# A change to a kernel

A Trainium2 kernel in Tile. Each change is traced through the code before it is run; then its result is given, and at the end why.

## The inputs

From the reference program:

~~~python
kernel_name = 'mk_decoder_postln_d1_seqx_r4_27f9b8'
~~~

The reference program's inputs, by name, type and shape:

~~~text
x: float32 [2, 1024, 256]
ctx_1024: float32 [2, 77, 256]
L0_attn_Wq: float32 [256, 1024]
L0_attn_Wk: float32 [256, 1024]
L0_attn_Wv: float32 [256, 1024]
L0_attn_Wo: float32 [1024, 256]
L0_attn_bo: float32 [256]
L0_xattn_w_q: float32 [256, 1024]
L0_xattn_w_k: float32 [256, 1024]
L0_xattn_w_v: float32 [256, 1024]
L0_xattn_w_o: float32 [1024, 256]
L0_ffn_w_r: float32 [256, 1]
L0_ffn_b_r: float32 [1]
L0_ffn_W1: float32 [256, 1024]
L0_ffn_b1: float32 [1024]
L0_ffn_W2: float32 [1024, 256]
L0_ffn_b2: float32 [256]
~~~

## The kernel

This version passes the check below. Parts that the changes do not touch are left out, as marked.

~~~python
from contextlib import ExitStack
import concourse.bass as bass
import concourse.tile as tile
from concourse import mybir
from concourse._compat import with_exitstack
from concourse.masks import make_causal_mask, make_identity, make_upper_triangular
F32 = mybir.dt.float32
U32 = mybir.dt.uint32
AF = mybir.ActivationFunctionType
ALU = mybir.AluOpType
AX = mybir.AxisListType
PSUM = bass.MemoryType.PSUM
DRAM = bass.MemoryType.DRAM
P, R32 = 128, 32
B, T, C = 2, 1024, 256
H, D = 16, 64
INNER = H * D
S = 77
FF = 1024
NT = T // P
NC = C // P
NP = INNER // P
NF = FF // P
NB = 512
KEEP = T // 2
SCALE = D**-0.5
EPS = 1e-5
MASKED = -1e30
@with_exitstack
def decoder_layer(
# ... lines 31 to 42 left out
    L0_xattn_w_o,
    L0_ffn_w_r,
    L0_ffn_b_r,
    L0_ffn_W1,
    L0_ffn_b1,
    L0_ffn_W2,
    L0_ffn_b2,
    rope_cos,
    rope_sin,
    out,
):
    nc = tc.nc
    V, A, G, TE = nc.vector, nc.scalar, nc.gpsimd, nc.tensor
    const = ctx.enter_context(tc.tile_pool(name="const", bufs=1))
    xpool = ctx.enter_context(tc.tile_pool(name="x", bufs=2))
    work = ctx.enter_context(tc.tile_pool(name="work", bufs=2))
    small = ctx.enter_context(tc.tile_pool(name="small", bufs=4))
    dram = ctx.enter_context(tc.tile_pool(name="dram", bufs=2, space=DRAM))
    turn = [0]
    def evacuate(dst, src):
        turn[0] ^= 1
        if turn[0]:
            V.tensor_copy(dst, src)
        else:
            A.copy(dst, src)
    ident = const.tile([P, P], F32)
    make_identity(nc, ident)
    causal = const.tile([P, P], F32)
    make_causal_mask(nc, causal, MASKED)
    neg_half = const.tile([P, 1], F32)
    G.memset(neg_half, -0.5)
    ones = const.tile([P, P], F32)
    G.memset(ones, 1.0)
    earlier = const.tile([P, P], F32)
    make_upper_triangular(nc, earlier, diag=False)
    place = const.tile([P, NT], F32)
    G.iota(place, [[P, NT]], 0, 1, allow_small_or_imprecise_dtypes=True)
    def load_wide(w, tag):
        t = wpool.tile([P, NC, INNER], F32, tag=tag, name=f"w_{tag}")
        nc.sync.dma_start(t, w.rearrange("(c p) n -> p c n", p=P))
        return t
    def load_tall(w):
        t = wpool.tile([P, NP, C], F32, tag="tall", name="w_tall")
        nc.sync.dma_start(t, w.rearrange("(c p) n -> p c n", p=P))
        return t
    def transposed_tile(dst, src, i, pool):
        pt = pool.tile([P, NC, P], F32, tag="t", name="pt_x")
        for c in range(NC):
            TE.transpose(pt[:, c, :], src[:, i, c * P : (c + 1) * P], ident)
        evacuate(dst[:, :, i * P : (i + 1) * P], pt)
    def layernorm(dst, y):
        st = small.tile([P, 6], F32, tag="st", name="st")
        V.bn_stats(st, y)
        mv = small.tile([P, 2], F32, tag="mv", name="mv", bufs=8)
        V.bn_aggr(mv, st)
        ve = small.tile([P, 1], F32, tag="ve", name="ve", bufs=8)
        V.tensor_scalar(ve, mv[:, 1:2], EPS, None, ALU.add)
        rs = small.tile([P, 1], F32, tag="rs", name="rs", bufs=8)
        G.tensor_tensor(rs, ve, neg_half, ALU.pow)
        return lambda: V.tensor_scalar(dst, y, mv[:, 0:1], rs, ALU.subtract, ALU.mult)
    def project_tile(attn_t, cols, w, pool, tag):
        po = pool.tile([P, C], F32, tag=tag, name="po_proj")
        for c in range(NP):
            TE.matmul(po, attn_t[:, c, cols], w[:, c, :], start=(c == 0), stop=(c == NP - 1))
        return po
    bo = const.tile([P, C], F32)
    b2 = const.tile([P, C], F32)
    b_r = const.tile([P, 1], F32)
    b1 = const.tile([P, NF], F32)
    w_r = const.tile([P, C], F32)
    cx = const.tile([S, B, C], F32)
    keys = [(b, hp) for b in range(B) for hp in range(NP)]
    groups = [(3, 1, 0), (4, 2), (5,), (6,), (7,)]
    K4 = T // R32
    early = ctx.enter_context(ExitStack())
    e1 = early.enter_context(tc.tile_pool(name="early1", bufs=1, side="right"))
    e2 = early.enter_context(tc.tile_pool(name="early2", bufs=2, side="right"))
    with (
        tc.tile_pool(name="self2", bufs=2) as s2,
        tc.tile_pool(name="self1", bufs=1) as s1,
        tc.tile_pool(name="ps_s", bufs=2, space=PSUM) as ps_s,
        tc.tile_pool(name="ring", bufs=4, space=PSUM) as ring,
    ):
        cx_t = e1.tile([P, NC, B, S], F32, name="cxT")
        cos = e1.tile([P, T], F32, tag="cos", name="cos")
        sin = e1.tile([P, T], F32, tag="sin", name="sin")
        fence = s1.tile([P, T], F32, name="fence")
        G.memset(fence[:, : T - P], 0.0)
        G.tensor_copy(fence[:, T - P :], causal)
        wo = s1.tile([P, NP, C], F32, name="wo")
        p_t = s1.tile([P, (NT + 1) * NT, P], F32, name="pT")
        attn_d = [dram.tile([NP, P, T], F32, tag="attn", name="attn_d") for _ in range(B)]
        x_ts = {}
        xs = [xpool.tile([P, NT, C + 1], F32, tag="x", name="x_0")]
        def load(t, src):
            return lambda: nc.sync.dma_start(t, src)
        def load_next(h):
            if h == 0:
                xs.append(xpool.tile([P, NT, C + 1], F32, tag="x", name="x_1"))
                G.iota(xs[1][:, :, C], [[P, NT]], T, 1, allow_small_or_imprecise_dtypes=True)
            t = slice(h * NT // 2, (h + 1) * NT // 2)
            nc.sync.dma_start(xs[1][:, t, :C], x[1].rearrange("(t p) c -> p t c", p=P)[:, t, :])
        outward = L0_attn_Wo.rearrange("(c p) n -> p c n", p=P)
        later = {
            0: [lambda: load_next(0)],
            1: [lambda: load_next(1)],
            2: [load(bo, L0_attn_bo.partition_broadcast(P))],
            3: [load(b2, L0_ffn_b2.partition_broadcast(P)), load(b_r, L0_ffn_b_r.partition_broadcast(P))],
            4: [
                load(w_r, L0_ffn_w_r.rearrange("c o -> (o c)").partition_broadcast(P)),
                load(b1, L0_ffn_b1.rearrange("(f p) -> p f", p=P)), load(cx, ctx_1024.rearrange("b s c -> s b c")),
            ],
            5: [load(wo[:, : NP // 2, :], outward[:, : NP // 2, :])],
            6: [load(wo[:, NP // 2 :, :], outward[:, NP // 2 :, :])],
        }
        NH = NT // 2
        def turn_x(b, first, last, pool=None):
            for i in range(first, last, 2):
                if i % NH == 0:
                    x_ts[b, i // NH] = e1.tile([P, NC, NB], F32, tag="xT", name=f"xT_{b}", bufs=3)
                pt = ring.tile([P, NC, 2, P], F32, tag="t", name="pt_x")
                for k in range(2):
                    for c in range(NC):
                        TE.transpose(pt[:, c, k, :], xs[b][:, i + k, c * P : (c + 1) * P], ident)
                keep = lambda pt=pt, i=i: A.copy(
                    x_ts[b, i // NH][:, :, i % NH * P : (i % NH + 2) * P], pt.rearrange("p c k q -> p c (k q)")
                )
                if b == 0 and i >= NH:
                    kept_later.append(keep)
                elif b == 0 and i == 0:
                    V.tensor_copy(x_ts[0, 0][:, :, : 2 * P], pt.rearrange("p c k q -> p c (k q)"))
                else:
                    keep()
        kept_later = []
        gate, final = [], []
        after = mybir.DependencyInfo(mybir.DependencyClass.Sync, mybir.DependencyReason.DATA)
        def begin(dst, src):
            ins = nc.sync.dma_start(dst, src)
            if gate:
                tc.add_manual_dep(ins.ins, gate.pop().ins.name, after, reason="the outputs' instructions come first")
        swapped = lambda t: t.rearrange("(h two) i n -> h two (i n)", two=2)
        pieces = [2, 1, 13, 13, 11, 10, 11, 12, 13, 12, 8, 9, 8, 8, 9, 0]
        left = [pieces[0]]
        def split(first, last, most):
            n = 4 if most == 4 and left[0] >= 8 else 2
            if left[0] < n - 1 or last - first < n * P:
                return [slice(first, last)]
            left[0] -= n - 1
            step = -(-(last - first) // n // P) * P
            return [slice(m, min(m + step, last)) for m in range(first, last, step)]
        def fill(n):
            t = ring.tile([P, NB], F32, tag="t", name="unread")
            for _ in range(n):
                TE.matmul(t, ident, ident.unsqueeze(1).to_broadcast([P, NB // P, P]), start=True, stop=True)
        class Pair:
            def __init__(self, n):
                self.n, (self.b, self.hp) = n, keys[n]
                self.pp, self.raw, self.turned, self.p, self.spans = {}, {}, {}, {}, {}
                self.w = self.kq = self.v = self.out = None
            def weights(self):
                if self.w is not None:
                    return
                self.w = e2.tile([P, NC, 3, P], F32, tag="w", name="w_pair")
                cols = slice(self.hp * P, (self.hp + 1) * P)
                for i, w in enumerate((L0_attn_Wk, L0_attn_Wq, L0_attn_Wv)):
                    begin(self.w[:, :, i, :], w.rearrange("(c p) n -> p c n", p=P)[:, :, cols])
            def project(self, of, n):
                if self.kq is None:
                    self.kq = s2.tile([P, 2, T], F32, tag="kq", name="kq")
                pp = self.pp[of, n] = ring.tile([P, NB], F32, tag="t", name="pp_kq")
                for cols in split(0, NB, 4):
                    for c in range(NC):
                        TE.matmul(
                            pp[:, cols], self.w[:, c, "kq".index(of), :], x_ts[self.b, n][:, c, cols],
                            start=(c == 0), stop=(c == NC - 1),
                        )
            def evacuated(self, of, n):
                if n not in self.raw:
                    self.raw[n] = e2.tile([P, 2, NB], F32, tag="raw", name="raw")
                A.copy(self.raw[n][:, "kq".index(of), :], self.pp[of, n])
            def swap(self, n):
                self.turned[n] = e2.tile([P, 2, NB], F32, tag="turned", name="turned")
                src, dst = swapped(self.raw[n]), swapped(self.turned[n])
                for i in range(2):
                    begin(dst[:, i, :], src[:, 1 - i, :])
            def twice(self, table, n):
                return table[:, n * NB : (n + 1) * NB].unsqueeze(1).to_broadcast([P, 2, NB])
            def cosine(self, n, E=G):
                E.tensor_tensor(self.kq[:, :, n * NB : (n + 1) * NB], self.raw[n], self.twice(cos, n), ALU.mult)
            def sine(self, n, E=G):
                E.tensor_tensor(self.turned[n], self.turned[n], self.twice(sin, n), ALU.mult)
            def rotated(self, n, E=G):
                dst = self.kq[:, :, n * NB : (n + 1) * NB]
                E.tensor_tensor(dst, dst, self.turned[n], ALU.add)
            def values(self, n):
                pv = self.pp["v", n] = ring.tile([P, NT // 2, P], F32, tag="t", name="pp_v")
                for i in range(NT // 2):
                    toks = slice(i * P, (i + 1) * P)
                    for c in range(NC):
                        TE.matmul(
                            pv[:, i, :], x_ts[self.b, 2 * n // NT][:, c, toks], self.w[:, c, 2, :],
                            start=(c == 0), stop=(c == NC - 1),
                        )
            def kept(self, n):
                if self.v is None:
                    self.v = e1.tile([P, NT, P], F32, tag="v", name="v")
                    self.v_d = dram.tile([4, R32, NT * P], F32, tag="v", name="v_d")
                A.copy(self.v[:, n : n + NT // 2, :], self.pp["v", n])
            def spread(self):
                begin(self.v_d.rearrange("r k e -> (r k) e"), self.v.rearrange("p n d -> p (n d)"))
            def copies(self):
                self.v4 = s1.tile([P, K4, P], F32, tag="v4", name="v4")
                for r in range(4):
                    (nc.scalar, nc.sync)[r % 2].dma_start(
                        self.v4[r * R32 : (r + 1) * R32, :, :].rearrange("k (c n) d -> k c (n d)", c=4),
                        self.v_d.rearrange("c k e -> k c e"),
                    )
            def scores(self, g):
                if g == 0:
                    self.sums = small.tile([P, 2, NT], F32, tag="sums", name="sums")
                spans, at = [], 0
                self.ps = [ps_s.tile([P, T], F32, tag="s", name="ps_scores") for _ in range(2)]
                for t in groups[g]:
                    end = at + (t + 1) * P
                    spans.append((t, slice(at, end)))
                    m = at
                    while m < end:
                        e = min(m - m % NB + NB, end)
                        for cols in split(m, e, 2):
                            for j in range(2):
                                rows = slice(j * D, (j + 1) * D)
                                TE.matmul(
                                    self.ps[j][:, cols], self.kq[rows, 1, t * P : (t + 1) * P],
                                    self.kq[rows, 0, cols.start - at : cols.stop - at], start=True, stop=True,
                                )
                        m = e
                    at = end
                self.spans[g] = spans
            def least(self, g, j):
                p = self.p[g, j] = s2.tile([P, T], F32, tag="p", name="p", bufs=5)
                neg = self.p[g, j, 0] = small.tile([P, len(groups[g])], F32, tag="neg", name="neg", bufs=6)
                for i, (t, span) in enumerate(self.spans[g]):
                    V.tensor_tensor_reduce(
                        p[:, span], self.ps[j][:, span], fence[:, T - (t + 1) * P :],
                        -SCALE, -MASKED, ALU.add, ALU.min, neg[:, i : i + 1],
                    )
            def exponentials(self, g, j):
                p, neg = self.p[g, j], self.p[g, j, 0]
                for i, (t, span) in enumerate(self.spans[g]):
                    A.activation(
                        p[:, span], p[:, span], AF.Exp, bias=neg[:, i : i + 1], scale=-1.0,
                        accum_out=self.sums[:, j, t : t + 1],
                    )
            def turn(self, g, j):
                for t, span in self.spans[g]:
                    first = (t, NT * (t + 1))[j]
                    step = (NT, 1)[j]
                    V.transpose(
                        p_t[:, first : first + t * step + 1 : step, :],
                        self.p[g, j][:, span].rearrange("p (n k) -> p n k", k=P),
                    )
            def sums_row(self):
                self.pr = ring.tile([2 * NT, P], F32, tag="t", name="pr_sums")
                TE.transpose(self.pr, self.sums.rearrange("p j t -> p (j t)"), ident)
            def inverse(self):
                self.inv = small.tile([2 * NT, P], F32, tag="inv", name="inv", bufs=2)
                V.reciprocal(self.inv, self.pr)
            def flat(self):
                self.inv_d = dram.tile([2, NT * P], F32, tag="inv", name="inv_d")
                begin(self.inv_d.rearrange("j (t q) -> (j t) q", q=P), self.inv)
            def along(self):
                self.over = s1.tile([P, NT, P], F32, tag="over", name="over")
                for j in range(2):
                    begin(
                        self.over[j * D : (j + 1) * D, :, :].rearrange("p t q -> p (t q)"),
                        self.inv_d[j, :].partition_broadcast(D),
                    )
            def output(self, n):
                if n == 0:
                    self.po = [ring.tile([P, NT, R32], F32, tag="t", name="po_self") for _ in range(4)]
                for k in range(4):
                    for j in range(2):
                        first = (NT * n + n, NT * (n + 1) + n)[j]
                        step = (1, NT)[j]
                        last = first + (NT - 1 - n) * step + 1
                        for r in range(k if n == NT - 1 else 0, 4):
                            rows = slice(r * R32, (r + 1) * R32)
                            ins = TE.matmul(
                                self.po[r][j * D : (j + 1) * D, n:, :],
                                self.v4[rows, NT * k + n, j * D : (j + 1) * D],
                                p_t[rows, first:last:step, k * R32 : (k + 1) * R32],
                                start=(n == 0 and k == 0), stop=(n == NT - 1 and k == r),
                            )
                if n in (1, NT - 1) and self.n < len(keys) - 1:
                    gate[:] = [ins]
                elif n == NT - 1:
                    final[:] = [ins]
            def gathered(self, r):
                if self.out is None:
                    self.out = s2.tile([P, NT, P], F32, tag="out", name="out_pair")
                A.copy(self.out[:, :, r * R32 : (r + 1) * R32], self.po[r])
            def gathered_scaled(self, r):
                if self.out is None:
                    self.out = s2.tile([P, NT, P], F32, tag="out", name="out_pair")
                span = slice(r * R32, (r + 1) * R32)
                V.tensor_tensor(self.out[:, :, span], self.po[r], self.over[:, :, span], ALU.mult)
            def scaled(self):
                G.tensor_tensor(self.out, self.out, self.over, ALU.mult)
            def store(self):
                begin(
                    attn_d[self.b][self.hp], self.out.rearrange("p t q -> p (t q)")
                )
        class Closing:
            def __init__(self, b, i):
                self.b, self.i, self.y = b, i, None
            def load(self):
                i, n = self.i, 1
                if self.b == 0:
                    self.n, at = NP, s2.tile([P, NP, P], F32, tag="at", name="attnT")
                else:
                    self.n, n = NP - 2, (2, 0, 2, 0, 1, 1, 2, 0)[i]
                    if n == 0:
                        self.at = closings[1][i - 1].whole[:, :, P:]
                        return
                    if n == 2:
                        at = s2.tile([P, 2, T], F32, tag="kq", name="attnT").rearrange("p i (c t) -> p (i c) t", t=2 * P)
                    else:
                        at = s2.tile([P, NP, P], F32, tag="at", name="attnT")
                self.whole, self.at = at, at[:, :, :P]
                if (self.b, i) == (1, 2):
                    gate[:] = final
                begin(
                    at[:, : self.n, :],
                    attn_d[self.b].rearrange("c p t -> p c t")[:, : self.n, i * P : (i + n) * P],
                )
            def project(self):
                self.xb = work.tile([P, C], F32, tag="xb", name="xb", bufs=6)
                G.tensor_tensor(self.xb, xs[self.b][:, self.i, :C], bo, ALU.add)
                if (self.b, self.i) == (0, NT - 1):
                    self.po = ps_s.tile([P, T], F32, tag="s", name="po_proj")[:, :C]
                else:
                    self.po = ring.tile([P, C], F32, tag="t", name="po_proj")
                for c in range(NP):
                    of = self.at[:, c, :] if c < self.n else pairs[c - NP].out[:, self.i, :]
                    TE.matmul(self.po, of, wo[:, c, :], start=(c == 0), stop=(c == NP - 1))
            def keep(self):
                self.y = work.tile([P, C], F32, tag="y", name="y", bufs=6)
                A.copy(self.y, self.po)
                self.po = self.y
            def norm(self):
                if self.y is None:
                    self.y = work.tile([P, C], F32, tag="y", name="y", bufs=6)
                V.tensor_tensor(self.y, self.po, self.xb, ALU.add)
                self.finish = layernorm(xs[self.b][:, self.i, :C], self.y)
        steps = [
            ("Eq0", 1), ("Ek0", 1), ("Ev4", 1), ("Eq1", 1), ("a0", 0), ("R40", -1), ("S0", 0), ("T00", 0), ("T01", 0),
            ("s1", 0), ("V0", -1), ("a1", 0), ("V1", -1), ("d0", 1), ("B", -2), ("S1", 0), ("V2", -1), ("T10", 0),
            ("V3", -1), ("V4", -1), ("T11", 0), ("S2", 0), ("X00", 0), ("V5", -1), ("R00", 0), ("X01", 0), ("R01", 0),
            ("c0", 1), ("Z", -15), ("X11", 0), ("T20", 0), ("V6", -1), ("T21", 0), ("V7", -1), ("w", 1), ("X10", 0),
            ("X20", 0), ("O1", -1), ("S3", 0), ("R10", 0), ("O0", -1), ("R11", 0), ("Q", -1), ("s0", 1), ("O3", -1),
            ("T31", 0), ("l", 0), ("C", 0), ("O2", -1), ("X31", 0), ("Pk1", 1), ("T30", 0), ("I", -1), ("Pv0", 2),
            ("X30", 0), ("M", -2), ("R20", 0), ("Ek1", 1), ("d1", 1), ("R31", 0), ("Ev0", 2), ("D", -1), ("S4", 0),
            ("R30", 0), ("Pq1", 2), ("L", 3), ("W", -2), ("A", 0), ("c1", 1), ("X21", 0), ("Pq0", 2), ("T41", 0),
            ("Pk0", 2), ("X41", 0), ("T40", 0), ("R21", 0), ("R41", 0), ("X40", 0), ("Pv4", 2),
        ]
        pairs = [Pair(n) for n in range(len(keys))]
        acts = {
            "P": lambda a, x: a.values(int(x[1])) if x[0] == "v" else a.project(x[0], int(x[1])),
            "E": lambda a, x: a.kept(int(x[1])) if x[0] == "v" else a.evacuated(x[0], int(x[1])),
            "d": lambda a, x: a.swap(int(x)),
            "c": lambda a, x: a.cosine(int(x)),
# ... lines 414 to 419 left out
            "T": lambda a, x: a.least(int(x[0]), int(x[1])),
# ... lines 421 to 431 left out
        opening = """
            1L 0Pk0 0Ek0 0Pq0 0Eq0 0H 0h 0Pq1 0c0 0d0 0s0 0a0 0Pk1 0Pv4 0Pv0 0Eq1 0S0 0Ek1 0Ev0 1Pk1 0T00 0d1 0Ev4 0T01
            1Pq1 0X00 0c1 0s1 0X01 1Eq1 1Ek1 1Pv0 0a1 0S1 2L 0R00 0w 0R01 1d1 1Pv4 1c1 1Pq0 1Pk0 0T10 0T11 0S2 1Ev4 0T21
            1Eq0 1Ek0 1d0 0X10 1Ev0 0l 1s1 1w 0X11 2Pq1 0T20 0R10 0S3 0R11 0X21 0X20 0T30 2Pk0 1a1 0T31 0X30 1c0 0S4
            0X31 0R20 1s0 0R30 0R21 1a0 2Eq1 0T40 3L 2Pv4 0T41 2Pv0 0X40 0X41 2Ek0 0R31 0R40 2Pq0 2Ev4 1S0 0R41 1T00
            2Eq0 2Ev0 0V0 1T01 0V1 2d0 0V2 1S1 1T11 0V3 1X00 0V4 0V5 1T10 1S2 1X01 1X11 1R00 0V6 0V7 2w 1X10 0O0 1T20
            1T21 1S3 1R10 1R01 0O1 2c0 1l 1X20 1T31 2Pk1 0O3 1T30 0O2 3Pv4 0Q 2Ek1 1S4 2c1 1X30 2s0 1X21 3Pq1 1R20 3Ev4
            3Pv0 2a0 1R11 3Pk0 0I 1T41 2d1 1R30 1X31 3Pq0 1T40 2S0 1R21 1X41 1X40 1R31 1R40 0D 1R41 2T00 3Ek0 2s1 3Eq1
            4L 2a1 3Eq0 3Ev0 1V0 1V1 3d0 0B 2T01 2X00 1V2 2S1 1V3 1V4 2T10 2T11 1V5 2R00 2S2 2X01 2T20 2T21 1V6 2X11
            2R01 1V7 3c0
        """
        ending = """
            14X10 12M 14X20 14S3 13O0 15s0 14X21 14R11 14R20 14l 13O1 14T31 14T30 14R21 14X30 14X31 15Pk1 15w 13Q 13I
            14S4 15Ek1 14T40 12W 4C 14T41 14X41 13O2 14R10 15a0 15d1 14R31 13O3 14R30 13D 14X40 15c1 14R40 14R41 15S0 4Y
            15T00 14V0 15T01 15X00 14V1 14V2 15X01 15s1 15a1 14V3 5A 13B 15R00 15S1 15T10 14V4 6A 15X10 14V5 15T11 15S2
            14V6 14V7 15X11 15R01 15T21 15l 15T20 13M 14O3 15S3 7A 15X20 5C 15X21 15R10 15T30 14O0 15T31 15R11 15X30
            15R21 14O1 15R30 15X31 13W 15S4 15R20 15T41 15T40 14Q 5U 14O2 15X41 14I 15R31 15X40 6C 15Q 2= 14D 15I 15R40
            6U 15R41 15V0 4Z 14B 5Y 15V1 15V2 0f 15V3 14M 1f 7C 15V4 15V5 5Z 6Y 15V6 6Z 15D 15V7 15B 2f 15O1 15O3 7U 0n
            15O2 15O0 0F 1F 2F 3f 1g 3F 2g 3g 7Y 4f 3z 0N 5f 7Z 4F 5F 1z 6f 6F 4g 0g 7f 2z 5g 5z 4z 6g 7F 7g 1N 6z 7z 0z
        """
        closings = [[Closing(b, i) for i in range(NT)] for b in range(B)]
        closing = {
            "A": (0, Closing.load), "C": (0, Closing.project), "Y": (0, Closing.norm), "Z": (0, lambda a: a.finish()),
            "U": (0, Closing.keep),
            "f": (1, Closing.load), "F": (1, Closing.project), "g": (1, Closing.norm), "z": (1, lambda a: a.finish()),
        }
        done, last = set(), len(keys) - 1
        def do(n, step):
            if (n, step) in done or not 0 <= n < (NT if step in closing else len(keys)):
                return
            if step in closing:
                b, act = closing[step]
                act(closings[b][n])
            elif step == "H":
                turn_x(0, NH, NT)
            elif step == "h":
                for keep in kept_later:
# ... lines 469 to 471 left out
            elif step == "n":
                turn_context()
            else:
                if n == last and step[0] == "O":
                    pairs[n].gathered_scaled(int(step[1]))
# ... lines 477 to 488 left out
        def follow(text):
            for item in text.split():
                step = item.lstrip("0123456789")
                n = int(item[: -len(step)])
                fill(n) if step == "=" else do(n, step)
        half = INNER // 2
        wide, tall = {}, []
        def load_cross(n):
            if n == 0:
                wide["k"] = [e1.tile([P, NC, half], F32, tag="xT", name="w_k2", bufs=3) for _ in range(2)]
                wide["q"] = [e2.tile([P, NC, half], F32, tag="turned", name="w_q2") for _ in range(2)]
                todo = (("k", L0_xattn_w_k), ("q", L0_xattn_w_q))
            else:
                wide["v"] = [e2.tile([P, NC, half], F32, tag="raw", name="w_v2") for _ in range(2)]
                tall.extend(e1.tile([P, NP // 2, C], F32, tag=tag, name="w_o2") for tag in ("cos", "sin"))
# ... lines 504 to 512 left out
        def turn_context():
            pt = ps_s.tile([P, T], F32, tag="s", name="pt_cx")[:, : NC * B * S].rearrange("p (c b s) -> p c b s", c=NC, b=B)
            for b in range(B):
                for c in range(NC):
                    TE.transpose(pt[:, c, b, :], cx[:, b, c * P : (c + 1) * P], ident[:S, :S])
            A.copy(cx_t, pt)
        with tc.manual_schedule():
# ... lines 520 to 531 left out
            for period in range(-8, len(keys)):
                for step, further in steps:
# ... lines 534 to 539 left out
                    elif step == "Z":
                        do(period - NP - 3, "Z")
                    else:
                        do(period + further, step)
                    if (last - 2, "V7") in done:
                        break
                else:
                    continue
                break
            follow(ending)
        x1s = xs
    HS = H * S
    NK = -(-HS // P)
    def pool(name, bufs, **more):
        return ctx.enter_context(tc.tile_pool(name=name, bufs=bufs, reuse_waits="tile", **more))
    c1 = pool("cross1", 1)
    c2 = pool("cross2", 2)
    ps_x = pool("ps_x", 2, space=PSUM)
    ring = pool("ring2", 4, space=PSUM)
    wqk = c1.tile([P, NC, B, H, S], F32, name="wqk")
    packed = [c1.tile([P, NK, C], F32, name=f"packed_{b}") for b in range(B)]
    vo_d = dram.tile([B, HS, C], F32, tag="vo", name="vo_d", bufs=1)
    class Prepare:
        def __init__(self):
            self.held = ExitStack()
            self.pool = self.held.enter_context(tc.tile_pool(name="prepare", bufs=1, reuse_waits="tile"))
        def context(self, of):
            t = self.pool.tile([P, NP, B, S], F32, name=f"{of}T")
            for h2 in range(0, NP, 2):
                pk = ring.tile([P, 2, B, S], F32, tag="t", name=f"pp_{of}2")
                for i in range(2):
                    w, hp = wide[of], h2 + i
                    m = NP // len(w)
                    for c in range(NC):
                        TE.matmul(
                            pk[:, i, :, :].rearrange("p b s -> p (b s)"),
                            w[hp // m][:, c, hp % m * P : (hp % m + 1) * P],
# ... lines 577 to 579 left out
                evacuate(t[:, h2 : h2 + 2, :, :], pk)
            return t
        def turn(self):
            self.wq_t = self.pool.tile([P, NP, C], F32, name="wqT")
            for h2 in range(0, NP, 2):
                pt = ring.tile([P, 2, C], F32, tag="t", name="pt_w")
                w = wide["q"][h2 * 2 // NP]
                for i in range(2):
                    hp = (h2 + i) % (NP // 2)
                    for c in range(NC):
                        TE.transpose(pt[:, i, c * P : (c + 1) * P], w[:, c, hp * P : (hp + 1) * P], ident)
                evacuate(self.wq_t[:, h2 : h2 + 2, :], pt)
        def fold_keys(self, k_t):
            for c in range(NC):
                for h0 in range(0, NP, 3):
                    n = min(3, NP - h0)
                    pa = ps_x.tile([P, 2, NB], F32, tag="sx", name="ps_wqk")
# ... lines 597 to 610 left out
        def fold_values(self, v_t, b, first=0, last=NP, keep=evacuate):
            if first == 0:
                self.vo = self.pool.tile([S, H, C], F32, name=f"vo_{b}")
            vo = self.vo
            heads = vo.rearrange("s (n j) c -> s n j c", j=2)
            for h0 in range(first, last, 2):
                pb = [ring.tile([S, 2, C], F32, tag="t", name="ps_vo") for _ in range(2)]
# ... lines 618 to 633 left out
    HH = H // 2
    Q = HH // 2
    NK2 = KEEP // P
    rows = out.rearrange("b t c -> (b t) c")
    sync = mybir.DependencyInfo(mybir.DependencyClass.Sync, mybir.DependencyReason.DATA)
    def disjoint(ins, group):
        tc.declare_no_dep(ins.ins, group=group, reason="other rows")
        tc.add_to_no_dep_group(group, ins.ins)
        return ins.ins
    class Router:
        def __init__(self, b):
            self.b, self.x2, self.scattered = b, x1s[b], []
            self.route = fp.tile([P, NT], F32, tag="route", name="route")
            self.count = fp.tile([P, NT], F32, tag="count", name="count")
            self.sums = [fp.tile([P, 4 + NT], F32, tag=f"sum{i}", name="sums") for i in range(4)]
            for t in self.sums:
                G.memset(t, 0.0)
            self.every = f1.tile([P, T], F32, tag="every", name="every")
            self.comp = dram.tile([T, C + 1], F32, tag="comp", name="comp")
        def weigh(self, i):
            dead = fp.tile([P, C], F32, tag="dead", name="dead")
            V.tensor_tensor_reduce(
                dead, self.x2[:, i, :C], w_r, 1.0, b_r, ALU.mult, ALU.add, self.route[:, i : i + 1]
            )
        def spread(self, first, last, copy=A.copy):
            for m in range(first, last, 4):
                e = min(m + 4, last)
                pt = ring.tile([P, 4, P], F32, tag="t", name="pt_r")
                for i in range(m, e):
                    TE.transpose(pt[:, i - m, :], self.route[:, i : i + 1].to_broadcast([P, P]), ident)
                copy(self.every[:, m * P : e * P], pt[:, : e - m, :].rearrange("p i n -> p (i n)"))
        def reach(self, i, first, last):
            dead = fp.tile([P, T], F32, tag="reach", name="reach")
            V.tensor_scalar(
                dead[:, : (last - first) * P], self.every[:, first * P : last * P], self.route[:, i : i + 1],
                self.count[:, i : i + 1] if first else 0.0, ALU.is_ge, ALU.add,
                accum_out=self.count[:, i : i + 1],
            )
        def select(self):
            s0, s1, s2, s3 = self.sums
            V.tensor_scalar(s0[:, 4:], self.count, KEEP - 0.5, None, ALU.is_lt)
            for src, dst, n in ((s0, s1, 1), (s1, s2, 2), (s2, s3, 4)):
                V.tensor_tensor(dst[:, 4:], src[:, 4:], src[:, 4 - n : 4 + NT - n], ALU.add)
        def slots(self):
            s0, s3 = self.sums[0], self.sums[3]
            pp = ring.tile([P, NT + 1], F32, tag="t", name="pp_slot")
            TE.matmul(pp, ones, s3[:, 3:], start=True, stop=False)
            TE.matmul(pp[:, :NT], earlier, s0[:, 4:], start=False, stop=True)
            self.above = fp.tile([P, NT + 1], F32, tag="above", name="above")
            V.tensor_copy(self.above, pp)
            ahead, number = self.above[:, :NT], self.above[:, NT : NT + 1]
            rest = fp.tile([P, NT], F32, tag="rest", name="rest")
            V.scalar_tensor_tensor(rest, place, number, ahead, ALU.add, ALU.subtract)
            less = fp.tile([P, NT], F32, tag="less", name="less")
            V.tensor_tensor(less, ahead, rest, ALU.subtract)
            V.tensor_tensor(less, less, s0[:, 4:], ALU.mult)
            self.slot = fp.tile([P, NT], U32, tag="slot", name="slot")
            V.tensor_tensor(self.slot, rest, less, ALU.add)
        def scatter(self, first, last, behind=None):
            for i in range(first, last):
                ins = G.indirect_dma_start(
                    self.comp[:, :], bass.IndirectOffsetOnAxis(ap=self.slot[:, i : i + 1], axis=0),
                    self.x2[:, i, :], None,
                )
                self.scattered.append(disjoint(ins, f"comp{self.b}"))
                if behind:
                    tc.add_manual_dep(ins.ins, behind.name, sync, reason="the weights of a tile come first")
        def load(self):
            self.left = fp.tile([P, NK2], U32, tag="left", name="left")
            V.tensor_scalar(self.left, place[:, :NK2], self.above[:, NT : NT + 1], None, ALU.is_ge)
            self.kept, self.rows = [], []
            for h in range(2):
                t = f1.tile([P, NK2, C + 1], F32, tag=f"kept{h}", name="kept")
                ins = nc.sync.dma_start(
                    t, self.comp[h * KEEP : (h + 1) * KEEP, :].rearrange("(j p) c -> p j c", p=P)
                )
                for of in self.scattered:
                    tc.add_manual_dep(ins.ins, of.name, sync, reason="all rows are there")
                self.kept.append(t)
        def ready(self):
            x2 = self.kept[0][:, :, :C]
            self.plus = fp.tile([P, NK2, C], F32, tag="plus", name="plus")
            V.tensor_tensor(self.plus, x2, b2.unsqueeze(1).to_broadcast([P, NK2, C]), ALU.add)
            self.double = fp.tile([P, NK2, C], F32, tag="double", name="double")
            V.tensor_tensor(self.double, x2, x2, ALU.add)
        def numbers(self):
            for t in self.kept:
                r = fp.tile([P, NK2], U32, tag="rows", name="rows", bufs=4)
                V.tensor_copy(r, t[:, :, C])
                self.rows.append(r)
        def write(self, h, j, z):
            ins = G.indirect_dma_start(
                rows, bass.IndirectOffsetOnAxis(ap=self.rows[h][:, j : j + 1], axis=0), z, None
            )
            disjoint(ins, "out")
        def turn(self):
            self.x_t = f1.tile([P, NC, KEEP], F32, tag="x2T", name="x2T")
            for j in range(0, NK2, 2):
                pt = ring.tile([P, NC, 2, P], F32, tag="t", name="pt_x")
                for i in range(2):
                    for c in range(NC):
                        TE.transpose(pt[:, c, i, :], self.kept[0][:, j + i, c * P : (c + 1) * P], ident)
                A.copy(self.x_t[:, :, j * P : (j + 2) * P], pt.rearrange("p c i q -> p c (i q)"))
        def hidden(self, f0, midst=None, when=2):
            if f0 == 0:
                self.h_t = f1.tile([P, NF, KEEP], F32, tag="h", name="hT")
            ph = ps_x.tile([P, 2, NB], F32, tag="sx", name="pp_h")
# ... lines 741 to 750 left out
        def layer(self, j):
            po = ring.tile([P, C], F32, tag="t", name="po_ffn")
            for f in range(NF):
                TE.matmul(
                    po, self.h_t[:, f, j * P : (j + 1) * P], w2[:, f, :], start=(f == 0), stop=(f == NF - 1)
                )
            y = fp.tile([P, C], F32, tag="yf", name="y", bufs=5)
            V.tensor_tensor(y, po, self.plus[:, j, :], ALU.add)
            V.copy_predicated(y, self.left[:, j : j + 1].to_broadcast([P, C]), self.double[:, j, :])
            return self.finish(0, j, y)
        def finish(self, h, j, y):
            last = layernorm(y, y)
            def write():
                last()
                self.write(h, j, y)
            return write
        def skipped(self, j):
            x2 = self.kept[1][:, j, :C]
            y = fp.tile([P, C], F32, tag="yf", name="y", bufs=5)
            V.tensor_tensor(y, x2, x2, ALU.add)
            return self.finish(1, j, y)
    class Tile_:
        def __init__(self, b, i):
            self.b, self.i = b, i
            self.x1 = x1s[b][:, i, :C]
        def turn(self):
            self.x_t = c2.tile([P, NC, P], F32, tag="x1T", name="x1T", bufs=3)
            pt = ring.tile([P, NC, P], F32, tag="t", name="pt_x")
            for c in range(NC):
                TE.transpose(pt[:, c, :], self.x1[:, c * P : (c + 1) * P], ident)
            A.copy(self.x_t, pt)
        def scores(self, hh):
            if hh == 0:
                self.e = c2.tile([P, H, S], F32, tag="e", name="e")
            ps = ps_x.tile([P, 2, NB], F32, tag="sx", name="ps_cross")
            for g in range(2):
                h = hh * HH + g * Q
                for c in range(NC):
                    TE.matmul(
                        ps[:, g, : Q * S], self.x_t[:, c, :],
                        wqk[:, c, self.b, h : h + Q, :].rearrange("p h s -> p (h s)"),
                        start=(c == 0), stop=(c == NC - 1),
                    )
            sc = ps[:, :, : Q * S].rearrange("p g (h s) -> p g h s", h=Q)
            top = small.tile([P, 2, Q], F32, tag="top2", name="top2")
            V.tensor_reduce(top, sc, AX.X, ALU.max, negate=True)
            e = self.e[:, hh * HH : (hh + 1) * HH, :]
            V.tensor_tensor(
                e.rearrange("p (g h) s -> p g h s", g=2), sc,
                top.unsqueeze(3).to_broadcast([P, 2, Q, S]), ALU.add,
            )
            A.activation(e, e, AF.Exp)
        def weights(self, hh):
            e = self.e[:, hh * HH : (hh + 1) * HH, :]
            sums = small.tile([P, HH], F32, tag="sums2", name="sums2")
            V.tensor_reduce(sums, e, AX.X, ALU.add)
            inv = small.tile([P, HH], F32, tag="inv2", name="inv2")
            V.reciprocal(inv, sums)
            G.tensor_tensor(e, e, inv.unsqueeze(2).to_broadcast([P, HH, S]), ALU.mult)
        def transposes(self, ahead=None):
            self.p_t = c2.tile([P, NK, P], F32, tag="pT2", name="pT2")
            e = self.e.rearrange("p h s -> p (h s)")
            for m in range(0, NK, 4):
                n = min(4, NK - m)
                pt = ring.tile([P, 4, P], F32, tag="t", name="pt_p2")
# ... lines 816 to 819 left out
                if ahead and m + n == NK:
                    ahead.x_t = c2.tile([P, NC, P], F32, tag="x1T", name="x1T", bufs=3)
# ... lines 822 to 829 left out
        def output(self, midst=None, when=NK // 2):
            po = ring.tile([P, C], F32, tag="t", name="po_cross")
            for k in range(NK):
                if midst and k == when:
                    midst()
                w = min(P, HS - k * P)
                TE.matmul(po, self.p_t[:w, k, :], packed[self.b][:w, k, :], start=(k == 0), stop=(k == NK - 1))
            y = work.tile([P, C], F32, tag="y", name="y", bufs=6)
            V.tensor_tensor(y, po, self.x1, ALU.add)
            last = layernorm(self.x1, y)
            def close():
                last()
                routers[self.b].weigh(self.i)
            return close
    tiles = [Tile_(b, i) for b in range(B) for i in range(NT)]
    def reaches(r, tiles_, first, last):
        for i in tiles_:
            r.reach(i, first, last)
    with tc.manual_schedule(engines={TE.engine, V.engine, A.engine}):
        first = Prepare()
# ... lines 850 to 919 left out
        def last_counts():
            r1.spread(7, NT, V.tensor_copy)
            reaches(r1, range(7), 7, NT)
            r1.reach(7, 0, NT)
            r1.select()
# ... lines 925 to 945 left out
_INS = [
# ... lines 947 to 950 left out
def _rope_tables():
    import numpy as np
    inv_freq = np.float32(1.0) / np.float32(10000.0) ** (np.arange(0, D, 2, dtype=np.float32) / np.float32(D))
    ang = np.arange(T, dtype=np.float32)[:, None] * inv_freq[None, :].astype(np.float32)
    cos = np.repeat(np.cos(ang).T, 2, axis=0)
    sin = np.repeat(np.sin(ang).T, 2, axis=0)
    sin[0::2] *= -1
    two = lambda a: np.ascontiguousarray(np.concatenate([a, a]).astype(np.float32))
    return {"rope_cos": two(cos), "rope_sin": two(sin)}
def kernel(**inputs):
# ... lines 961 to 966 left out
    for name, a in given.items():
        arrays[f"in_{name}_dram"] = a
        args.append(nc.dram_tensor(f"in_{name}_dram", a.shape, mybir.dt.from_np(a.dtype), kind="ExternalInput").ap())
    args.append(nc.dram_tensor("out_0_dram", (B, T, C), F32, kind="ExternalOutput").ap())
# ... lines 971 to 975 left out
~~~

## The check

Each version is built for the chip and then run in the instruction-level simulator with its race detector on. The run must end, and the outputs must be finite and agree with the reference within bounds. A version can fail by a data race, a semaphore race, a deadlock, NaN or inf, wrong values, a read of memory that it has not written, or a refusal by the build. The simulator fills memory that was never written with NaN and refuses most reads of bytes that still belong to an earlier tile. Tile gives a tile its slot at its first write; tiles of one tag take their slots in the order in which the code first writes them, while other ready work may be reordered; a deadlock over slots is found when the kernel is built.

## Change 1, to the kernel above

~~~diff
--- before.py
+++ after.py
@@ -67,8 +67,6 @@
             A.copy(dst, src)
     ident = const.tile([P, P], F32)
     make_identity(nc, ident)
-    causal = const.tile([P, P], F32)
-    make_causal_mask(nc, causal, MASKED)
     neg_half = const.tile([P, 1], F32)
     G.memset(neg_half, -0.5)
     ones = const.tile([P, P], F32)
@@ -106,14 +104,12 @@
             TE.matmul(po, attn_t[:, c, cols], w[:, c, :], start=(c == 0), stop=(c == NP - 1))
         return po
     bo = const.tile([P, C], F32)
-    b2 = const.tile([P, C], F32)
     b_r = const.tile([P, 1], F32)
     b1 = const.tile([P, NF], F32)
-    w_r = const.tile([P, C], F32)
     cx = const.tile([S, B, C], F32)
     keys = [(b, hp) for b in range(B) for hp in range(NP)]
     groups = [(3, 1, 0), (4, 2), (5,), (6,), (7,)]
-    K4 = T // R32
+    K4 = T // R32 // 2
     early = ctx.enter_context(ExitStack())
     e1 = early.enter_context(tc.tile_pool(name="early1", bufs=1, side="right"))
     e2 = early.enter_context(tc.tile_pool(name="early2", bufs=2, side="right"))
@@ -128,9 +124,10 @@
         sin = e1.tile([P, T], F32, tag="sin", name="sin")
         fence = s1.tile([P, T], F32, name="fence")
         G.memset(fence[:, : T - P], 0.0)
-        G.tensor_copy(fence[:, T - P :], causal)
+        make_causal_mask(nc, fence[:, T - P :], MASKED)
         wo = s1.tile([P, NP, C], F32, name="wo")
-        p_t = s1.tile([P, (NT + 1) * NT, P], F32, name="pT")
+        p_t = s1.tile([P, 4, (NT + 1) * NT, R32], F32, name="pT")
+        far = s1.tile([P, 4, NT // 2 + 1, NT // 2, R32], F32, name="far")
         attn_d = [dram.tile([NP, P, T], F32, tag="attn", name="attn_d") for _ in range(B)]
         x_ts = {}
         xs = [xpool.tile([P, NT, C + 1], F32, tag="x", name="x_0")]
@@ -147,9 +144,8 @@
             0: [lambda: load_next(0)],
             1: [lambda: load_next(1)],
             2: [load(bo, L0_attn_bo.partition_broadcast(P))],
-            3: [load(b2, L0_ffn_b2.partition_broadcast(P)), load(b_r, L0_ffn_b_r.partition_broadcast(P))],
+            3: [load(b_r, L0_ffn_b_r.partition_broadcast(P))],
             4: [
-                load(w_r, L0_ffn_w_r.rearrange("c o -> (o c)").partition_broadcast(P)),
                 load(b1, L0_ffn_b1.rearrange("(f p) -> p f", p=P)), load(cx, ctx_1024.rearrange("b s c -> s b c")),
             ],
             5: [load(wo[:, : NP // 2, :], outward[:, : NP // 2, :])],
@@ -245,11 +241,12 @@
                         )
             def kept(self, n):
                 if self.v is None:
-                    self.v = e1.tile([P, NT, P], F32, tag="v", name="v")
-                    self.v_d = dram.tile([4, R32, NT * P], F32, tag="v", name="v_d")
-                A.copy(self.v[:, n : n + NT // 2, :], self.pp["v", n])
+                    self.v = {}
+                self.v[n] = (e1, e2)[n // NH].tile([P, NH, P], F32, tag=f"v{n}", name="v")
+                A.copy(self.v[n], self.pp["v", n])
             def spread(self):
-                begin(self.v_d.rearrange("r k e -> (r k) e"), self.v.rearrange("p n d -> p (n d)"))
+                self.v_d = dram.tile([4, R32, NH * P], F32, tag="v", name="v_d")
+                begin(self.v_d.rearrange("r k e -> (r k) e"), self.v[0].rearrange("p n d -> p (n d)"))
             def copies(self):
                 self.v4 = s1.tile([P, K4, P], F32, tag="v4", name="v4")
                 for r in range(4):
@@ -298,9 +295,16 @@
                     first = (t, NT * (t + 1))[j]
                     step = (NT, 1)[j]
                     V.transpose(
-                        p_t[:, first : first + t * step + 1 : step, :],
-                        self.p[g, j][:, span].rearrange("p (n k) -> p n k", k=P),
+                        p_t[:, :, first : first + t * step + 1 : step, :].rearrange("p c n q -> p n c q"),
+                        self.p[g, j][:, span].rearrange("p (n c q) -> p n c q", c=4, q=R32),
                     )
+            def joined(self):
+                for k in range(4):
+                    for r in range(4):
+                        begin(
+                            far[k * R32 : (k + 1) * R32, r, :, :, :].rearrange("p m t q -> p m (t q)"),
+                            p_t[r * R32 : (r + 1) * R32, k, NH * NT :, :].rearrange("p (m t) q -> p m (t q)", t=NT)[:, :, NH * R32 :],
+                        )
             def sums_row(self):
                 self.pr = ring.tile([2 * NT, P], F32, tag="t", name="pr_sums")
                 TE.transpose(self.pr, self.sums.rearrange("p j t -> p (j t)"), ident)
@@ -320,18 +324,27 @@
             def output(self, n):
                 if n == 0:
                     self.po = [ring.tile([P, NT, R32], F32, tag="t", name="po_self") for _ in range(4)]
-                for k in range(4):
-                    for j in range(2):
-                        first = (NT * n + n, NT * (n + 1) + n)[j]
-                        step = (1, NT)[j]
-                        last = first + (NT - 1 - n) * step + 1
-                        for r in range(k if n == NT - 1 else 0, 4):
-                            rows = slice(r * R32, (r + 1) * R32)
+                def across(j, i, m):
+                    first = (m * i + i, m * (i + 1) + i)[j]
+                    step = (1, m)[j]
+                    return slice(first, first + (NT - 1 - n) * step + 1, step)
+                heads = [slice(j * D, (j + 1) * D) for j in range(2)]
+                if n < NH:
+                    for k in range(4):
+                        for j, cols in enumerate(heads):
+                            for r in range(4):
+                                rows = slice(r * R32, (r + 1) * R32)
+                                ins = TE.matmul(
+                                    self.po[r][cols, n:, :], self.v4[rows, NH * k + n, cols],
+                                    p_t[rows, k, across(j, n, NT), :], start=(n == 0 and k == 0), stop=False,
+                                )
+                else:
+                    for r in range(4):
+                        for j, cols in enumerate(heads):
                             ins = TE.matmul(
-                                self.po[r][j * D : (j + 1) * D, n:, :],
-                                self.v4[rows, NT * k + n, j * D : (j + 1) * D],
-                                p_t[rows, first:last:step, k * R32 : (k + 1) * R32],
-                                start=(n == 0 and k == 0), stop=(n == NT - 1 and k == r),
+                                self.po[r][cols, n:, :], self.v[NH][:, n - NH, cols],
+                                far[:, r, :, :, :].rearrange("p m t q -> p (m t) q")[:, across(j, n - NH, NH), :],
+                                start=False, stop=(n == NT - 1),
                             )
                 if n in (1, NT - 1) and self.n < len(keys) - 1:
                     gate[:] = [ins]
@@ -403,7 +416,7 @@
             ("T31", 0), ("l", 0), ("C", 0), ("O2", -1), ("X31", 0), ("Pk1", 1), ("T30", 0), ("I", -1), ("Pv0", 2),
             ("X30", 0), ("M", -2), ("R20", 0), ("Ek1", 1), ("d1", 1), ("R31", 0), ("Ev0", 2), ("D", -1), ("S4", 0),
             ("R30", 0), ("Pq1", 2), ("L", 3), ("W", -2), ("A", 0), ("c1", 1), ("X21", 0), ("Pq0", 2), ("T41", 0),
-            ("Pk0", 2), ("X41", 0), ("T40", 0), ("R21", 0), ("R41", 0), ("X40", 0), ("Pv4", 2),
+            ("Pk0", 2), ("X41", 0), ("T40", 0), ("R21", 0), ("R41", 0), ("J", 0), ("X40", 0), ("Pv4", 2),
         ]
         pairs = [Pair(n) for n in range(len(keys))]
         acts = {
@@ -417,6 +430,7 @@
             "l": lambda a, x: a.copies(),
             "L": lambda a, x: a.weights(),
             "S": lambda a, x: a.scores(int(x)),
+            "J": lambda a, x: a.joined(),
             "T": lambda a, x: a.least(int(x[0]), int(x[1])),
             "X": lambda a, x: a.exponentials(int(x[0]), int(x[1])),
             "R": lambda a, x: a.turn(int(x[0]), int(x[1])),
@@ -433,20 +447,20 @@
             1L 0Pk0 0Ek0 0Pq0 0Eq0 0H 0h 0Pq1 0c0 0d0 0s0 0a0 0Pk1 0Pv4 0Pv0 0Eq1 0S0 0Ek1 0Ev0 1Pk1 0T00 0d1 0Ev4 0T01
             1Pq1 0X00 0c1 0s1 0X01 1Eq1 1Ek1 1Pv0 0a1 0S1 2L 0R00 0w 0R01 1d1 1Pv4 1c1 1Pq0 1Pk0 0T10 0T11 0S2 1Ev4 0T21
             1Eq0 1Ek0 1d0 0X10 1Ev0 0l 1s1 1w 0X11 2Pq1 0T20 0R10 0S3 0R11 0X21 0X20 0T30 2Pk0 1a1 0T31 0X30 1c0 0S4
-            0X31 0R20 1s0 0R30 0R21 1a0 2Eq1 0T40 3L 2Pv4 0T41 2Pv0 0X40 0X41 2Ek0 0R31 0R40 2Pq0 2Ev4 1S0 0R41 1T00
+            0X31 0R20 1s0 0R30 0R21 1a0 2Eq1 0T40 3L 2Pv4 0T41 2Pv0 0X40 0X41 2Ek0 0R31 0R40 2Pq0 2Ev4 1S0 0R41 0J 1T00
             2Eq0 2Ev0 0V0 1T01 0V1 2d0 0V2 1S1 1T11 0V3 1X00 0V4 0V5 1T10 1S2 1X01 1X11 1R00 0V6 0V7 2w 1X10 0O0 1T20
             1T21 1S3 1R10 1R01 0O1 2c0 1l 1X20 1T31 2Pk1 0O3 1T30 0O2 3Pv4 0Q 2Ek1 1S4 2c1 1X30 2s0 1X21 3Pq1 1R20 3Ev4
-            3Pv0 2a0 1R11 3Pk0 0I 1T41 2d1 1R30 1X31 3Pq0 1T40 2S0 1R21 1X41 1X40 1R31 1R40 0D 1R41 2T00 3Ek0 2s1 3Eq1
+            3Pv0 2a0 1R11 3Pk0 0I 1T41 2d1 1R30 1X31 3Pq0 1T40 2S0 1R21 1X41 1X40 1R31 1R40 0D 1R41 1J 2T00 3Ek0 2s1 3Eq1
             4L 2a1 3Eq0 3Ev0 1V0 1V1 3d0 0B 2T01 2X00 1V2 2S1 1V3 1V4 2T10 2T11 1V5 2R00 2S2 2X01 2T20 2T21 1V6 2X11
             2R01 1V7 3c0
         """
         ending = """
             14X10 12M 14X20 14S3 13O0 15s0 14X21 14R11 14R20 14l 13O1 14T31 14T30 14R21 14X30 14X31 15Pk1 15w 13Q 13I
-            14S4 15Ek1 14T40 12W 4C 14T41 14X41 13O2 14R10 15a0 15d1 14R31 13O3 14R30 13D 14X40 15c1 14R40 14R41 15S0 4Y
+            14S4 15Ek1 14T40 12W 4C 14T41 14X41 13O2 14R10 15a0 15d1 14R31 13O3 14R30 13D 14X40 15c1 14R40 14R41 14J 15S0 4Y
             15T00 14V0 15T01 15X00 14V1 14V2 15X01 15s1 15a1 14V3 5A 13B 15R00 15S1 15T10 14V4 6A 15X10 14V5 15T11 15S2
             14V6 14V7 15X11 15R01 15T21 15l 15T20 13M 14O3 15S3 7A 15X20 5C 15X21 15R10 15T30 14O0 15T31 15R11 15X30
             15R21 14O1 15R30 15X31 13W 15S4 15R20 15T41 15T40 14Q 5U 14O2 15X41 14I 15R31 15X40 6C 15Q 2= 14D 15I 15R40
-            6U 15R41 15V0 4Z 14B 5Y 15V1 15V2 0f 15V3 14M 1f 7C 15V4 15V5 5Z 6Y 15V6 6Z 15D 15V7 15B 2f 15O1 15O3 7U 0n
+            6U 15R41 15J 15V0 4Z 14B 5Y 15V1 15V2 0f 15V3 14M 1f 7C 15V4 15V5 5Z 6Y 15V6 6Z 15D 15V7 15B 2f 15O1 15O3 7U 0n
             15O2 15O0 0F 1F 2F 3f 1g 3F 2g 3g 7Y 4f 3z 0N 5f 7Z 4F 5F 1z 6f 6F 4g 0g 7f 2z 5g 5z 4z 6g 7F 7g 1N 6z 7z 0z
         """
         closings = [[Closing(b, i) for i in range(NT)] for b in range(B)]
@@ -559,6 +573,10 @@
     wqk = c1.tile([P, NC, B, H, S], F32, name="wqk")
     packed = [c1.tile([P, NK, C], F32, name=f"packed_{b}") for b in range(B)]
     vo_d = dram.tile([B, HS, C], F32, tag="vo", name="vo_d", bufs=1)
+    b2 = c1.tile([P, C], F32, name="b2")
+    w_r = c1.tile([P, C], F32, name="w_r")
+    nc.sync.dma_start(w_r, L0_ffn_w_r.rearrange("c o -> (o c)").partition_broadcast(P))
+    nc.sync.dma_start(b2, L0_ffn_b2.partition_broadcast(P))
     class Prepare:
         def __init__(self):
             self.held = ExitStack()
~~~

### Trace

**Step 1. The diff, hunk by hunk.**
- `causal` leaves `const`; the mask is built straight into `fence[:, T - P :]`.
- `b2` and `w_r` leave `const` for pool `cross1`, with two `nc.sync` loads after the self-attention block; their loads leave `later[3]` and `later[4]`.
- `K4` goes from 32 to 16, so `v4` is [128, 16, 128].
- `p_t` becomes [128, 4, 72, 32]; `far` [128, 4, 5, 4, 32] is new in `s1`.
- `kept` makes two tiles, tag `v0` in `e1` (bufs=1) and tag `v4` in `e2` (bufs=2). `spread` sends only `v[0]`, with `v_d` of NH*P columns.
- `turn` writes the new `p_t` layout; `joined` copies from `p_t` to `far` with 16 DMAs.
- `output` uses `v4` and `p_t` for n < 4, and `v[NH]` and `far` for n >= 4.
- `J` enters `steps`, `acts`, `opening` and `ending`.

**Step 2. Mask.** Does any byte of `fence` stay unwritten? `G.memset(fence[:, : T - P], 0.0)` covers columns 0 to 895 and `make_causal_mask` takes the [128, 128] rest. The shape equals that of the old `causal`, and no printed line still names `causal`. Closed.

**Step 3. Moved constants.** Who writes `b2` and `w_r` before `ready` and `weigh` read them? The two `nc.sync.dma_start` lines after `vo_d` do, under the same names and shapes. Their slots overlie self-attention tiles whose users all come earlier in program order, so the wait for those tiles can be met. Closed.

**Step 4. Space.** Per partition, small tiles rounded to 32 bytes: const 4736, x 16448, work 12288, small about 2752. `e1` is 1248 + 4096 + 4096 + 12288 + 2048 = 23776. `e2` is 6144 + 8192 + 8192 + 4096 = 26624. `s2` is 16384 + 20480 + 8192 + 8192 = 53248. `s1` is 4096 + 8192 + 36864 + 8192 + 4096 + 10240 = 71680. The sum is 211552. The Trainium skill's SBUF page gives about 208 KiB usable. It fits by about 1.2 KiB, as far as the printed tiles go.

**Step 5. Index arithmetic.**
- `copies` with c=4, n=4 gives `v4[r*32+a, 4k+n, d] = v[0][k*32+a, n, d]`, which `NH * k + n` matches.
- `turn`: head 0 goes to index 8n+t, head 1 to 8(t+1)+n, at most 71.
- `joined` takes indices 32 to 71 as m=0..4 and t=4..7, so `far` index 4m + t'. Source and destination are both [32, 5, 128].
- `across(0, i, 4)` starts at 5i with 4-i entries; `across(1, i, 4)` starts at 4(i+1)+i with step 4. Both match. All 20 entries of `far` are covered by t = 4..7.
- The first matmul, n=0 and k=0, starts every column of `po[r]` for each head's two quadrants; later ones accumulate, and `far` has no start. The index work is sound.

**Step 6. Row tiles and banks.** Could the 128-row matmuls collide with the 32-row ones in one bank? Each `po[r]` has its own bank and receives only row tile r for n < 4. A full-height matmul occupies all row groups, and the Trainium skill's TensorE page says matmuls start and end in program order. No collision is established.

**Step 7. Is `J` placed after every `turn` it reads?** In `opening`, `0R40 0R41 0J` follows all of 0R10 to 0R31, and `1J` follows all of pair 1's. In `ending`, 14J and 15J also follow R40 and R41. In `steps`, however, the tail is `("R41", 0), ("J", 0), ("X40", 0)`, and R40 is `("R40", -1)`, done at the head of the next period. For pair 2, 2J comes in period 2, then 2X40, then 2R40 in period 3. So 2J reads indices 39, 47, 55 and 63 (head 0, t=7, keys 512 to 1023) as pair 1 left them. They are written and finite, but stale. Pairs 2 to 13 would use the previous pair's exponentials for the last 128 queries of head 0: wrong values, if the kernel runs.

**Step 8. Lifetime of the tiles of tag `v4` in `e2`.** Before the change `v` was read only by `spread`, so one slot was enough. Now `output(n)` for n >= 4 reads `self.v[NH][:, n - NH, cols]`, so the tile lives until V7. Are two slots enough? The order in `opening` is:
- `0Ev4`: first slot.
- `1Ev4`: second slot.
- `... 2Pq0 2Ev4 1S0 0R41 0J 1T00 2Eq0 2Ev0 0V0 ... 0V4 0V5 ... 0V6 0V7`.

`2Ev4` first-writes a third tile while pair 0's tile still has its readers 0V4 to 0V7 ahead. Pair 1's tile is likewise unread. So `A.copy(self.v[n], self.pp["v", n])` for pair 2 must wait for 0V7 on TensorE.

**Step 9. Does 0V7 depend on that copy?** 0V0 takes four tiles: `self.po = [ring.tile(...) for _ in range(4)]`, tag `t`, and `ring` has bufs=4. The ring tiles written just before are 2Pk0, 2Pv4, 2Pv0, 2Pq0, in that order; no `Q` or `H` item falls between. All four must be released. 2Pv4's tile is read by 2Ev4, the waiting copy. Hence 2Ev4 waits for 0V7, 0V7 follows 0V0 in the TensorE order, and 0V0's accumulators need 2Pv4's slot, released only by 2Ev4. In addition 2Eq0 and 2Ev0 stand behind 2Ev4 in the scalar engine's order, so 2Pq0 and 2Pv0 cannot be released either. The cycle closes.

**Step 10. Can another order escape?** The opening is a hand-written order, and tiles of one tag take slots in the order of the code. The steady list repeats the shape: `("Ev4", 1)` at the head of a period precedes `("V4", -1)` to `("V7", -1)`, so pairs n-1, n and n+1 overlap, with `("Pv4", 2)` at the end of the previous period holding a ring slot. The mapping of `V` to `output` is in a left-out line, but only `output` runs over 0 to 7 and matches eight `V` steps, while `O` is gathered.

**Step 11. Tag `v0`.** `1Ev0` comes after `0w`, the only reader of pair 0's `v[0]`. One slot suffices. Closed.

**Step 12. Weighing.** Two faults stand. The stale read by `J` in the steady periods needs a finished run to show. The slot cycle over `v4` and `ring` occurs at the third pair on every schedule that keeps the written order, and is met while the kernel is being built. The forecast is a deadlock, found by the build.

Verdict before the run: it deadlocks (chance of passing: 3 in 100).

### Result

The version deadlocked.

~~~text
DeadlockException: Deadlock detected!
Tile v_429 (needed by I-430, InstTensorCopy from kernel.py::246) is waiting for a slot of tag 'v4' of pool 'early2' (bufs=2); all of that tag's slots are held by v_238, v_322.
Tile po_self_466 (needed by I-470, InstMatmult from kernel.py::337) is waiting for a slot of tag 't' of pool 'ring' (bufs=4); all of that tag's slots are held by po_self_465, pp_kq_426, pp_v_399, pp_v_411.
If the tiles on a line above must be live at the same time, raise bufs= for their tag or give some of them another tag.
  line 989, in kernel: with tile.TileContext(nc) as tc:
~~~

## Trying a fix

Steps 8 and 9 found it: v_238 and v_322 hold both slots, v_429 waits in I-430, and pp_v_399, pp_kq_426 and pp_v_411 block po_self_466. Three live pairs need three slots, paid for by `cx_t` sharing `v0`. Step 7's early `J` must follow `R40`.

~~~diff
--- before.py
+++ after.py
@@ -120,5 +120,5 @@
         tc.tile_pool(name="ring", bufs=4, space=PSUM) as ring,
     ):
-        cx_t = e1.tile([P, NC, B, S], F32, name="cxT")
+        cx_t = e1.tile([P, NC, B, S], F32, tag="v0", name="cxT")
         cos = e1.tile([P, T], F32, tag="cos", name="cos")
         sin = e1.tile([P, T], F32, tag="sin", name="sin")
@@ -243,5 +243,5 @@
                 if self.v is None:
                     self.v = {}
-                self.v[n] = (e1, e2)[n // NH].tile([P, NH, P], F32, tag=f"v{n}", name="v")
+                self.v[n] = (e1, e2)[n // NH].tile([P, NH, P], F32, tag=f"v{n}", name="v", bufs=(1, 3)[n // NH])
                 A.copy(self.v[n], self.pp["v", n])
             def spread(self):
@@ -409,5 +409,5 @@
                 self.finish = layernorm(xs[self.b][:, self.i, :C], self.y)
         steps = [
-            ("Eq0", 1), ("Ek0", 1), ("Ev4", 1), ("Eq1", 1), ("a0", 0), ("R40", -1), ("S0", 0), ("T00", 0), ("T01", 0),
+            ("Eq0", 1), ("Ek0", 1), ("Ev4", 1), ("Eq1", 1), ("a0", 0), ("R40", -1), ("J", -1), ("S0", 0), ("T00", 0), ("T01", 0),
             ("s1", 0), ("V0", -1), ("a1", 0), ("V1", -1), ("d0", 1), ("B", -2), ("S1", 0), ("V2", -1), ("T10", 0),
             ("V3", -1), ("V4", -1), ("T11", 0), ("S2", 0), ("X00", 0), ("V5", -1), ("R00", 0), ("X01", 0), ("R01", 0),
@@ -417,5 +417,5 @@
             ("X30", 0), ("M", -2), ("R20", 0), ("Ek1", 1), ("d1", 1), ("R31", 0), ("Ev0", 2), ("D", -1), ("S4", 0),
             ("R30", 0), ("Pq1", 2), ("L", 3), ("W", -2), ("A", 0), ("c1", 1), ("X21", 0), ("Pq0", 2), ("T41", 0),
-            ("Pk0", 2), ("X41", 0), ("T40", 0), ("R21", 0), ("R41", 0), ("J", 0), ("X40", 0), ("Pv4", 2),
+            ("Pk0", 2), ("X41", 0), ("T40", 0), ("R21", 0), ("R41", 0), ("X40", 0), ("Pv4", 2),
         ]
         pairs = [Pair(n) for n in range(len(keys))]
~~~

2Ev4 takes a third slot, and 3Ev4 follows 0V7, so three suffice. Step 4's 211552 bytes gain 2048 and lose 1248: 212352 of about 212,800. `cx_t` is first written at 0n, after 15w, the last reader of `v0`. `J` of pair p-1 now follows R40 and precedes the next pair's R00. The thin margin, the left-out lines and the mix of 32-row and 128-row matmuls in one bank, never yet run, are the risks. Chance of passing: 70 in 100.

The patched version passed the check.

The check passes: with a third `v4` slot the build ends, and the space total, a forecast, was not contradicted. The patched version was not run on a chip. The patch cures the fault and keeps the change. It gives up `cx_t`'s own space, so that copy waits for 15w; `J` waits for `R40`. No run tested the `J` hunks alone. Delaying 2Pv4 and 2Ev4, and their entries in `steps`, may have been another place to mend; no run tried it.

## Why change 1 failed

The deciding rule is a slot count: when all the slots of a tag are held by tiles whose last reads are still ahead, the first write of a further tile waits until one of them has had its last read, and it is a deadlock if all of those last reads in turn wait for the write. It comes from the code and the message. Before the change `v` was read only by `spread`, so its slot was free early.

The second fault, read from `steps`, has its own rule: a copy must follow, in program order, every write it is meant to carry.

On a chip. The build stops while the instructions are being ordered, so no program exists and nothing reaches a chip.

The trace in hindsight. Steps 8 and 9 decided it, and the message confirms their cycle. Step 4 recounts to 211552 bytes; the patched version stands at 212352 of about 212,800, as far as the printed tiles go.

Step 10 rests on a left-out line for the name `V`, and Step 11 on one for `w`; the message fits `V` as `output`.

Step 7's second fault, `J` before the same pair's `R40` in `steps`, was not reached, since the build stopped earlier. The patched version does not have it: `("J", -1)` now follows `("R40", -1)`. Its pass also bears out Step 6 for the check: the 32-row and 128-row matmuls into one bank raised no error there.

To carry over. When a tile gains a later reader, count how many tiles of its tag are live together, first written and with their last read still ahead, and compare that with `bufs`. Then check whether those last reads all wait for the blocked write, through a slot that the write's instruction frees, through data, or through the order on an engine.
